# Rework of the kernel's tail: last shared down-projection in two column halves, interleaved step and turn products on TensorE, final result copies shared between ScalarE and VectorE

A Trainium2 kernel in raw Bass, reviewed for correctness before it was run.

## The reference

~~~python
import numpy as np
import jax
import jax.numpy as jnp
def _softmax(x, axis=-1):
    return jax.nn.softmax(x, axis=axis)
def _gelu(x):
    return jax.nn.gelu(x, approximate=True)
def _silu(x):
    return jax.nn.silu(x)
def _sigmoid(x):
    return jax.nn.sigmoid(x)
def _layernorm(x, axis=-1, eps=1e-05):
    m = jnp.mean(x, axis=axis, keepdims=True)
    v = jnp.var(x, axis=axis, keepdims=True)
    return (x - m) / jnp.sqrt(v + eps)
def _scatter_add(tgt, idx, src, axis=0):
    return tgt.at[idx].add(src)
def _segment_sum(src, seg, n):
    return jax.ops.segment_sum(src, seg, n)
kernel_name = 'mk_cond_resid_d2_seqx_r8_de8ce0'
def setup_inputs(seed: int=0):
    np.random.seed(seed)
    _w = jnp.asarray
    def _rec_inputs():
        import jax
        import jax.numpy as jnp
        _rk = jax.random.key(seed)
        x = -0.0005207 + 1.001 * jax.random.normal(jax.random.fold_in(_rk, 1), (16, 128, 128), jnp.float32)
        _lenS = 128 - jax.random.randint(jax.random.fold_in(_rk, 7), (16,), 0, max(1, 128 // 4) + 1, jnp.int32)
        _lenS2 = 128 - jax.random.randint(jax.random.fold_in(_rk, 8), (16,), 0, max(1, 128 // 4) + 1, jnp.int32)
        fside_Bx8_0 = jax.random.uniform(jax.random.fold_in(_rk, 11), (16, 8), jnp.float32, 0.0, 0.556406)
        condB_sharedgateprob = jax.random.uniform(jax.random.fold_in(_rk, 12), (16,), jnp.float32, 0.0, 0.794948)
        itok_B_1_98 = jax.random.randint(jax.random.fold_in(_rk, 13), (16,), 1, 99, jnp.int32)
        return (x, fside_Bx8_0, condB_sharedgateprob, itok_B_1_98)
    x, fside_Bx8_0, condB_sharedgateprob, itok_B_1_98 = _rec_inputs()
    def _L0_cond_setup():
        import jax, jax.numpy as jnp
        import numpy as np
        E, B, S, D, F = (8, 2, 128, 128, 512)
        key = jax.random.key(seed)
        ks = jax.random.split(key, 9)
        sc_d = 1.0 / np.sqrt(D)
        sc_f = 1.0 / np.sqrt(F)
        hidden_states = jax.random.normal(ks[0], (B, S, D), dtype=jnp.float32)
        gating_probs = jax.nn.softmax(jax.random.normal(ks[1], (B, E), dtype=jnp.float32), axis=-1)
        shared_gate_prob = jax.nn.sigmoid(jax.random.normal(ks[2], (B, 1), dtype=jnp.float32))
        Wg = jax.random.normal(ks[3], (E, D, F), dtype=jnp.float32) * sc_d
        Wu = jax.random.normal(ks[4], (E, D, F), dtype=jnp.float32) * sc_d
        Wd = jax.random.normal(ks[5], (E, F, D), dtype=jnp.float32) * sc_f
        Sg = jax.random.normal(ks[6], (D, F), dtype=jnp.float32) * sc_d
        Su = jax.random.normal(ks[7], (D, F), dtype=jnp.float32) * sc_d
        Sd = jax.random.normal(ks[8], (F, D), dtype=jnp.float32) * sc_f
        return {'hidden_states': hidden_states, 'gating_probs': gating_probs, 'shared_gate_prob': shared_gate_prob, 'Wg': Wg, 'Wu': Wu, 'Wd': Wd, 'Sg': Sg, 'Su': Su, 'Sd': Sd}
    _L0_cond_all = _L0_cond_setup()
    _L0_cond_in = {k: v for k, v in _L0_cond_all.items() if k in ('Wg', 'Wu', 'Wd', 'Sg', 'Su', 'Sd')}
    del _L0_cond_all
    def _L1_cond_setup():
        import jax, jax.numpy as jnp
        import numpy as np
        B = 128
        D = 128
        K = 100
        key = jax.random.key(seed)
        kx, kt, ks = jax.random.split(key, 3)
        x = jax.random.normal(kx, (B, D, D), dtype=jnp.float32)
        T = jax.random.normal(kt, (K, D, D), dtype=jnp.float32)
        fwd_steps = jax.random.randint(ks, (B,), 1, K + 1, dtype=jnp.int64)
        return {'x': x, 'fwd_steps': fwd_steps, 'T': T}
    _L1_cond_all = _L1_cond_setup()
    _L1_cond_in = {k: v for k, v in _L1_cond_all.items() if k in ('T',)}
    del _L1_cond_all
    return {'x': x, 'fside_Bx8_0': fside_Bx8_0, 'condB_sharedgateprob': condB_sharedgateprob, 'itok_B_1_98': itok_B_1_98, 'L0_cond_Wg': _L0_cond_in['Wg'], 'L0_cond_Wu': _L0_cond_in['Wu'], 'L0_cond_Wd': _L0_cond_in['Wd'], 'L0_cond_Sg': _L0_cond_in['Sg'], 'L0_cond_Su': _L0_cond_in['Su'], 'L0_cond_Sd': _L0_cond_in['Sd'], 'L1_cond_T': _L1_cond_in['T']}
def reference(x, fside_Bx8_0, condB_sharedgateprob, itok_B_1_98, L0_cond_Wg, L0_cond_Wu, L0_cond_Wd, L0_cond_Sg, L0_cond_Su, L0_cond_Sd, L1_cond_T):
    import jax
    import jax.numpy as jnp
    def _L0_cond_ref(hidden_states, gating_probs, shared_gate_prob, Wg, Wu, Wd, Sg, Su, Sd):
        import jax, jax.numpy as jnp
        import numpy as np
        E, B, S, D, F = (8, 2, 128, 128, 512)
        h = hidden_states
        g = jnp.einsum('bsd,edf->ebsf', h, Wg)
        u = jnp.einsum('bsd,edf->ebsf', h, Wu)
        expert_outs = jnp.einsum('ebsf,efd->ebsd', jax.nn.silu(g) * u, Wd)
        expert_output = jnp.einsum('be,ebsd->bsd', gating_probs, expert_outs)
        shared = jnp.einsum('bsf,fd->bsd', jax.nn.silu(h @ Sg) * (h @ Su), Sd)
        sg = shared_gate_prob[:, :, None]
        return (1.0 - sg) * expert_output + sg * shared
    def _L1_cond_ref(x, fwd_steps, T):
        import jax, jax.numpy as jnp
        import numpy as np
        B = 128
        D = 128
        K = 100
        Tb = T[fwd_steps - 1]
        return jnp.einsum('bij,bjk->bik', Tb, x)
    x = x + _L0_cond_ref(x, fside_Bx8_0, condB_sharedgateprob[:, None], L0_cond_Wg, L0_cond_Wu, L0_cond_Wd, L0_cond_Sg, L0_cond_Su, L0_cond_Sd)
    x = x + _L1_cond_ref(x, itok_B_1_98, L1_cond_T)
    return x
_drawn_inputs = setup_inputs
def setup_inputs(seed=0):
    import zlib
    import numpy as np
    out = dict(_drawn_inputs(seed))
    spreads = {}
    factors = {}
    for name, (base, spread) in spreads.items():
        noise = np.random.default_rng([zlib.crc32(name.encode()), seed]).standard_normal(out[name].shape)
        drawn = base * np.exp(spread * noise) if base else spread * noise
        out[name] = jnp.asarray(drawn.astype(out[name].dtype))
    for name, factor in factors.items():
        out[name] = (out[name] * factor).astype(out[name].dtype)
    return out
~~~

## The kernel before

This version passed the check below.

~~~python
from contextlib import ExitStack
import concourse.bass as bass
from concourse import mybir
P = 128
F32 = mybir.dt.float32
F32R = mybir.dt.float32r
ALU = mybir.AluOpType
ACT = mybir.ActivationFunctionType
def moe_then_step_kernel(
    nc: bass.Bass,
    xT: bass.AP,
    side: bass.AP,
    step: bass.AP,
    W_all: bass.AP,
    TT: bass.AP,
    z: bass.AP,
    out: bass.AP,
):
    S, B, D = out.shape
    E = W_all.shape[0] - 1
    NC = W_all.shape[1]
    K = TT.shape[0]
    assert S == P and D == P
    BT = 4
    NT = B // BT
    W = BT * S
    U = NT * NC
    N_ROUTED = E * U
    N = N_ROUTED + U
    HR = 4
    LAG = 2
    PEEL_ACT = 6
    PEEL_DVE = 5
    EARLY = 3
    assert NC == 4 and NT == 4 and E % 2 == 0
    with ExitStack() as ctx:
        def sb(name, shape, dt=F32):
            return ctx.enter_context(nc.sbuf_tensor(name, shape, dt))
        def sem(name):
            return ctx.enter_context(nc.semaphore(name))
        zero = sb("zero", [P, P])
        x_hi = sb("x_hi", [P, NT, W], F32R)
        x_lo = sb("x_lo", [P, NT, W], F32R)
        w_raw = sb("w_raw", [P, 2, NC, 3, P])
        w_hi = sb("w_hi", [P, 2, NC, 3, P], F32R)
        w_lo = sb("w_lo", [P, 2, NC, 3, P], F32R)
        silu_g = sb("silu_g", [P, 2, W])
        h_hi = sb("h_hi", [P, HR, W], F32R)
        h_lo = sb("h_lo", [P, HR, W], F32R)
        scaled = sb("scaled", [P, 2, W])
        acc = sb("acc", [P, NT, W])
        yT = sb("yT", [P, NT, W])
        yB = sb("yB", [P, 2, W])
        y = sb("y", [P, B, D])
        res = sb("res", [P, B, D])
        T_plus = sb("T_plus", [P, B, P])
        ident = sb("ident", [P, P])
        side_b = sb("side_b", [P, (E + 1) * B])
        rest_b = sb("rest_b", [P, B])
        coef = sb("coef", [P, (E + 1) * B])
        silu_0 = sb("silu_0", [P, 1])
        g_bank = [ctx.enter_context(nc.psum_tensor(f"g_bank{i}", [P, W], F32)) for i in range(2)]
        u_bank = [ctx.enter_context(nc.psum_tensor(f"u_bank{i}", [P, W], F32)) for i in range(HR)]
        o_bank = [ctx.enter_context(nc.psum_tensor(f"o_bank{i}", [P, W], F32)) for i in range(2)]
        x_in = [sem(f"x_in{i}") for i in range(3)]
        wc0_in = [sem(f"wc0_in{i}") for i in range(3)]
        wd0_in = sem("wd0_in")
        w_in = [sem(f"w_in{s}") for s in range(2)]
        c_in = sem("c_in")
        T_in = sem("T_in")
        yB_done = sem("yB_done")
        z_out = sem("z_out")
        y_in = [sem(f"y_in{t}") for t in range(2)]
        late_done = sem("late_done")
        zero_done = sem("zero_done")
        ident_done = sem("ident_done")
        coef_step = sem("coef_step")
        x_rounded = sem("x_rounded")
        w0_rounded = sem("w0_rounded")
        w_rounded = sem("w_rounded")
        w_ready = sem("w_ready")
        g_done = sem("g_done")
        g_read = sem("g_read")
        u_done = sem("u_done")
        h_done = sem("h_done")
        h_rounded = sem("h_rounded")
        split_done = sem("split_done")
        o_done = sem("o_done")
        scaled_done = sem("scaled_done")
        acc_done = sem("acc_done")
        T_done = sem("T_done")
        yT_done = sem("yT_done")
        y_turned = sem("y_turned")
        y_done = sem("y_done")
        r_done = sem("r_done")
        res_done = sem("res_done")
        stored = sem("stored")
        parts = [(t * BT, BT) for t in range(NT - 1)] + [((NT - 1) * BT + b, 1) for b in range(BT)]
        last_part = len(parts) - 1
        parts_of = [[i for i, (b, _) in enumerate(parts) if b // BT == t] for t in range(NT)]
        def part_bank(i):
            b, nb = parts[i]
            return [o_bank[1], g_bank[0], o_bank[0]][i] if nb == BT else u_bank[b % BT]
        MOVED = 2
        TURN_BLOCKS = [N_ROUTED + NC * t + NC + LAG + 1 for t in range(MOVED)]
        STEP_0 = N_ROUTED + 12
        COPY_0 = N_ROUTED + 13
        SCALE_2 = N_ROUTED + 14
        Q = 32
        block = ctx.enter_context(nc.Block())
        @block.sync
        def _(sp):
            def load_expert(slot, e):
                sp.dma_start(w_raw[:, slot, :, :, :], W_all[e, :, :, :, :].rearrange("a c p m f -> p (a c) m f")).then_inc(w_in[slot], 16)
            def load_x(t0, t1, s):
                sp.dma_start(acc[:, t0:t1, :], xT[t0:t1, :, :].rearrange("t p w -> p t w")).then_inc(s, 16)
            load_x(0, 1, x_in[0])
            sp.dma_start(w_raw[:, 0, 0, 0:2, :], W_all[0, 0, :, 0:2, :]).then_inc(wc0_in[0], 16)
            sp.dma_start(w_raw[:, 0, 1, 0:2, :], W_all[0, 1, :, 0:2, :]).then_inc(wc0_in[1], 16)
            sp.dma_start(w_raw[:, 0, 2:NC, 0:2, :], W_all[0, 2:NC, :, 0:2, :].rearrange("c p m f -> p c m f")).then_inc(wc0_in[2], 16)
            sp.dma_start(w_raw[:, 0, :, 2, :], W_all[0, :, :, 2, :].rearrange("c p f -> p c f")).then_inc(wd0_in, 16)
            load_x(1, 2, x_in[1])
            sp.dma_start(side_b[:, :], side).then_inc(c_in, 16)
            load_x(2, NT, x_in[2])
            load_expert(1, slice(1, 2))
            sp.wait_ge(split_done, EARLY)
            with sp.Fori(1, E // 2) as pair:
                for slot in range(2):
                    sp.wait_ge(w_ready, 2 * NC * pair + NC * (slot - 1))
                    load_expert(slot, bass.ds(2 * pair + slot, 1))
            with sp.Fori(0, B) as b:
                which = sp.value_load(step[bass.ds(b, 1)].rearrange("(a n) -> a n", a=1), min_val=1, max_val=K)
                sp.dma_start(T_plus[:, bass.ds(b, 1), :], TT[bass.ds(which - 1, 1), :, :].rearrange("n j i -> j n i")).then_inc(T_in, 16)
            sp.wait_ge(w_ready, NC * (E - 1))
            load_expert(0, slice(E, E + 1))
            for t in range(MOVED):
                sp.wait_ge(yB_done, t + 1)
                sp.dma_start(z[t, :, :, :].rearrange("b p f -> p b f"),
                             yB[:, t, :].rearrange("p (b f) -> p b f", b=BT)).then_inc(z_out, 16)
                sp.wait_ge(z_out, 16 * (t + 1))
                for q in range(P // Q):
                    sp.dma_start(y[q * Q:(q + 1) * Q, t * BT:(t + 1) * BT, :].rearrange("p b (i c) -> p (b i) c", c=Q),
                                 z[t, :, :, q * Q:(q + 1) * Q].rearrange("b (i p) c -> p (b i) c", p=Q)).then_inc(y_in[t], 16)
            def store(first, last):
                b0, b1 = parts[first][0], parts[last][0] + parts[last][1]
                sp.dma_start(out[:, b0:b1, :], res[:, b0:b1, :]).then_inc(stored, 16)
            sp.wait_ge(res_done, 1)
            store(0, 0)
            sp.wait_ge(late_done, 1)
            store(1, 1)
            for first, last in [(NT - 2, NT - 2), (NT - 1, NT), (NT + 1, NT + 2)]:
                sp.wait_ge(res_done, last)
                store(first, last)
            sp.wait_ge(stored, 16 * (NT + 1))
        @block.gpsimd
        def _(pool):
            nc.gpsimd.memset(ident[:, :], 0.0).then_inc(ident_done, 1)
            pool.wait_ge(ident_done, 1)
            nc.gpsimd.affine_select(out=ident[:, :], in_=ident[:, :], compare_op=ALU.not_equal, fill=1.0, base=0,
                                    pattern=[[-1, P]], channel_multiplier=1).then_inc(ident_done, 1)
            def low_part(slot, c, m):
                return nc.gpsimd.tensor_tensor(w_lo[:, slot, c, m, :], w_raw[:, slot, c, m, :],
                                               w_hi[:, slot, c, m, :].bitcast(F32), ALU.subtract)
            def split_chunk(slot, c, count):
                nc.gpsimd.tensor_copy(w_hi[:, slot, c, :, :], w_raw[:, slot, c, :, :]).then_inc(w_rounded, 1)
                pool.wait_ge(w_rounded, count + 1)
                low_part(slot, c, slice(0, 3)).then_inc(w_ready, 1)
            pool.wait_ge(w0_rounded, 1)
            low_part(0, 0, slice(0, 2)).then_inc(w_ready, 1)
            pool.wait_ge(split_done, EARLY)
            low_part(0, 2, slice(0, 2)).then_inc(w_ready, 1)
            low_part(0, 3, slice(0, 2)).then_inc(w_ready, 1)
            pool.wait_ge(w0_rounded, 3)
            low_part(0, slice(0, NC), 2).then_inc(w_ready, 1)
            def split_x(t):
                pool.wait_ge(x_rounded, t + 1)
                nc.gpsimd.tensor_tensor(x_lo[:, t, :], acc[:, t, :], x_hi[:, t, :].bitcast(F32),
                                        ALU.subtract).then_inc(acc_done, 1)
            split_x(1)
            pool.wait_ge(c_in, 16)
            share_b = side_b[:, E * B:(E + 1) * B]
            nc.gpsimd.tensor_scalar(rest_b[:, :], share_b, -1.0, 1.0, ALU.mult, ALU.add).then_inc(coef_step, 1)
            nc.gpsimd.tensor_copy(coef[:, E * B:(E + 1) * B], share_b).then_inc(coef_step, 1)
            pool.wait_ge(coef_step, 2)
            nc.gpsimd.tensor_tensor(coef[:, 0:E * B].rearrange("p (e b) -> p e b", b=B),
                                    side_b[:, 0:E * B].rearrange("p (e b) -> p e b", b=B),
                                    rest_b[:, :].unsqueeze(1).to_broadcast([P, E, B]), ALU.mult).then_inc(coef_step, 1)
            for t in range(2, NT):
                split_x(t)
            with pool.Fori(0, E, 2) as e:
                for par in range(2):
                    slot = (par + 1) % 2
                    for t in range(NT):
                        group = NT * (e + par) + t
                        if t == 0:
                            pool.wait_ge(w_in[slot], 8 * e + 16)
                        pool.wait_ge(acc_done, group + NT - 1)
                        pool.wait_ge(scaled_done, group + 1)
                        nc.gpsimd.tensor_tensor(acc[:, t, :], acc[:, t, :], scaled[:, t % 2, :], ALU.add).then_inc(acc_done, 1)
                        if t < 2:
                            for c in (2 * t, 2 * t + 1):
                                split_chunk(slot, c, NC * (e + par) + c)
            def add_unit(t):
                tile = slice(t * BT, (t + 1) * BT)
                nc.gpsimd.tensor_tensor(T_plus[:, tile, :], T_plus[:, tile, :],
                                        ident[:, :].unsqueeze(1).to_broadcast([P, BT, P]), ALU.add).then_inc(T_done, 1)
            pool.wait_ge(T_in, 16 * B)
            for t in range(NT):
                add_unit(t)
        @block.scalar
        def _(act):
            def silu(n, k):
                act.wait_ge(g_done, n + 1)
                nc.scalar.activation(silu_g[:, k % 2, :], g_bank[k % 2][:, :], ACT.Silu).then_inc(g_read, 1)
            def round_h(n, k):
                act.wait_ge(h_done, n + 1)
                nc.scalar.activation(h_hi[:, k % HR, :], u_bank[k % HR][:, :], ACT.Copy).then_inc(h_rounded, 1)
            def copy_y(i):
                b, nb = parts[i]
                act.wait_ge(y_turned, i - 1)
                nc.scalar.activation(y[:, b:b + nb, :], part_bank(i)[:, 0:nb * D].rearrange("p (b d) -> p b d", b=nb),
                                     ACT.Copy).then_inc(y_done, 1)
            def round_x(t):
                act.wait_ge(x_in[min(t, 2)], 16)
                nc.scalar.activation(x_hi[:, t, :], acc[:, t, :], ACT.Copy).then_inc(x_rounded, 1)
            def round_w0(c, m):
                nc.scalar.activation(w_hi[:, 0, c, m, :], w_raw[:, 0, c, m, :], ACT.Copy).then_inc(w0_rounded, 1)
            act.wait_ge(zero_done, 1)
            nc.scalar.activation(silu_0[:, :], zero[:, 0:1], ACT.Silu)
            for c in range(2):
                act.wait_ge(wc0_in[c], 16)
                round_w0(c, slice(0, 2))
            silu(0, 0)
            act.wait_ge(wd0_in, 16)
            round_w0(slice(0, NC), 2)
            silu(1, 1)
            round_h(0, 0)
            round_x(1)
            for n in range(2, PEEL_ACT):
                silu(n, n)
                round_h(n - 1, n - 1)
                if n >= PEEL_ACT - 2:
                    round_x(NT - PEEL_ACT + n)
            with act.Fori(0, N_ROUTED, U) as n0:
                for k in range(PEEL_ACT, U + PEEL_ACT):
                    silu(n0 + k, k)
                    round_h(n0 + k - 1, k - 1)
            for n in range(N_ROUTED + PEEL_ACT, N + 1):
                if n < N:
                    silu(n, n)
                round_h(n - 1, n - 1)
            copy_y(NT - 2)
            late = slice(BT, 2 * BT)
            act.wait_ge(r_done, 2)
            nc.scalar.activation(res[:, late, :], part_bank(1)[:, :].rearrange("p (b d) -> p b d", b=BT), ACT.Copy).then_inc(late_done, 1)
            for i in range(NT - 1, len(parts)):
                copy_y(i)
        @block.vector
        def _(dve):
            def make_h(n, k):
                dve.wait_ge(g_read, n + 1)
                dve.wait_ge(u_done, n + 1)
                nc.vector.tensor_tensor(u_bank[k % HR][:, :], u_bank[k % HR][:, :], silu_g[:, k % 2, :],
                                        ALU.mult).then_inc(h_done, 1)
            def split_h(n, k):
                dve.wait_ge(h_rounded, n + 1)
                nc.vector.tensor_tensor(h_lo[:, k % HR, :], u_bank[k % HR][:, :], h_hi[:, k % HR, :].bitcast(F32),
                                        ALU.subtract).then_inc(split_done, 1)
            def scale_group(m0, t):
                dve.wait_ge(o_done, m0 + t + 1)
                dve.wait_ge(acc_done, m0 + t + NT - 2)
                nc.vector.tensor_tensor(scaled[:, t % 2, :].rearrange("p (b s) -> p b s", b=BT),
                                        o_bank[t % 2][:, :].rearrange("p (b s) -> p b s", b=BT),
                                        coef[:, bass.ds(m0 * BT + t * BT, BT)].unsqueeze(2).to_broadcast([P, BT, S]),
                                        ALU.mult).then_inc(scaled_done, 1)
            def add_shared(b):
                t, j = divmod(b, BT)
                s = slice(j * S, (j + 1) * S)
                nc.vector.scalar_tensor_tensor(out=yT[:, t, s], in0=o_bank[t % 2][:, s], scalar=coef[:, E * B + b:E * B + b + 1],
                                               in1=acc[:, t, s], op0=ALU.mult, op1=ALU.add).then_inc(yT_done, 1)
            def copy_result(i):
                b, nb = parts[i]
                dve.wait_ge(r_done, i + 1)
                nc.vector.tensor_copy(res[:, b:b + nb, :], part_bank(i)[:, 0:nb * D].rearrange("p (b d) -> p b d", b=nb))\
                    .then_inc(res_done, 1)
            nc.vector.memset(zero[:, :], 0.0).then_inc(zero_done, 1)
            dve.wait_ge(x_in[0], 16)
            nc.vector.tensor_copy(x_hi[:, 0, :], acc[:, 0, :]).then_inc(x_rounded, 1)
            dve.wait_ge(x_rounded, 1)
            nc.vector.tensor_tensor(x_lo[:, 0, :], acc[:, 0, :], x_hi[:, 0, :].bitcast(F32), ALU.subtract).then_inc(split_done, 1)
            dve.wait_ge(w0_rounded, 2)
            nc.vector.tensor_tensor(w_lo[:, 0, 1, 0:2, :], w_raw[:, 0, 1, 0:2, :], w_hi[:, 0, 1, 0:2, :].bitcast(F32),
                                    ALU.subtract).then_inc(split_done, 1)
            dve.wait_ge(wc0_in[2], 16)
            nc.vector.tensor_copy(w_hi[:, 0, 2:NC, 0:2, :], w_raw[:, 0, 2:NC, 0:2, :]).then_inc(split_done, 1)
            make_h(0, 0)
            make_h(1, 1)
            split_h(0, 0)
            for n in range(2, PEEL_DVE):
                make_h(n, n)
                split_h(n - 1, n - 1)
            with dve.Fori(0, E * NT, NT) as m0:
                for k in range(PEEL_DVE, U + PEEL_DVE):
                    if k == NC + LAG:
                        dve.wait_ge(coef_step, 3)
                    if k in range(NC + LAG, U + PEEL_DVE, NC):
                        scale_group(m0, (k - NC - LAG) // NC)
                    make_h(m0 * NC + k, k)
                    split_h(m0 * NC + k - 1, k - 1)
            for n in range(N_ROUTED + PEEL_DVE, N + 1):
                if n + 1 in TURN_BLOCKS:
                    t = TURN_BLOCKS.index(n + 1)
                    dve.wait_ge(o_done, E * NT + t + 1)
                    dve.wait_ge(acc_done, NT - 1 + E * NT)
                    for j in range(BT):
                        add_shared(t * BT + j)
                if n in TURN_BLOCKS:
                    t = TURN_BLOCKS.index(n)
                    dve.wait_ge(yT_done, BT * (t + 1))
                    nc.vector.transpose(yB[:, t, :], yT[:, t, :]).then_inc(yB_done, 1)
                if n == COPY_0:
                    copy_result(0)
                if n in (SCALE_2, SCALE_2 + 1):
                    dve.wait_ge(o_done, E * NT + NT - 1)
                    for b in range(2):
                        add_shared((NT - 2) * BT + 2 * (n - SCALE_2) + b)
                if n < N:
                    make_h(n, n)
                split_h(n - 1, n - 1)
            dve.wait_ge(o_done, E * NT + NT)
            for j in range(BT):
                add_shared((NT - 1) * BT + j)
            for i in range(NT - 2, len(parts)):
                copy_result(i)
        @block.tensor
        def _(pe):
            def product(bank, w, x_h, x_l, start, stop):
                nc.tensor.matmul(bank, w_hi[:, w[0], w[1], w[2], :], x_h, start=start, stop=False)
                nc.tensor.matmul(bank, w_hi[:, w[0], w[1], w[2], :], x_l, start=False, stop=False)
                return nc.tensor.matmul(bank, w_lo[:, w[0], w[1], w[2], :], x_h, start=False, stop=stop)
            def project_g(n, k):
                t, c = k % U // NC, k % NC
                pe.wait_ge(g_read, n - 1)
                product(g_bank[k % 2][:, :], (k // U % 2, c, 0), x_hi[:, t, :], x_lo[:, t, :],
                        True, True).then_inc(g_done, 1)
            def project_u(n, k):
                t, c = k % U // NC, k % NC
                if k >= LAG:
                    pe.wait_ge(split_done, EARLY + n + 1 - HR)
                product(u_bank[k % HR][:, :], (k // U % 2, c, 1), x_hi[:, t, :], x_lo[:, t, :],
                        True, True).then_inc(u_done, 1)
            def project_down(n, k):
                t, c, slot = k % U // NC, k % NC, k % HR
                w = (k // U % 2, c, 2)
                pe.wait_ge(h_rounded, n + 1)
                nc.tensor.matmul(o_bank[t % 2][:, :], w_hi[:, w[0], w[1], w[2], :], h_hi[:, slot, :], start=c == 0, stop=False)
                nc.tensor.matmul(o_bank[t % 2][:, :], w_lo[:, w[0], w[1], w[2], :], h_hi[:, slot, :], start=False, stop=False)
                pe.wait_ge(split_done, EARLY + n + 1)
                last = nc.tensor.matmul(o_bank[t % 2][:, :], w_hi[:, w[0], w[1], w[2], :], h_lo[:, slot, :],
                                        start=False, stop=c == NC - 1)
                if c == NC - 1:
                    last.then_inc(o_done, 1)
            def turn_y(i):
                b, nb = parts[i]
                pe.wait_ge(yT_done, b + nb)
                for j in range(nb):
                    t, s = (b + j) // BT, ((b + j) % BT) * S
                    last = nc.tensor.transpose(part_bank(i)[:, j * D:(j + 1) * D], yT[:, t, s:s + S], ident[:, :])
                last.then_inc(y_turned, 1)
            def step_y(i):
                b, nb = parts[i]
                pe.wait_ge(T_done, b // BT + 1)
                if i < MOVED:
                    pe.wait_ge(y_in[i], 64)
                else:
                    pe.wait_ge(y_done, i - 1)
                for j in range(nb):
                    last = nc.tensor.matmul(part_bank(i)[:, j * D:(j + 1) * D], T_plus[:, b + j, :], y[:, b + j, :],
                                            start=True, stop=True)
                last.then_inc(r_done, 1)
            def warm_up(n):
                for _ in range(n):
                    nc.tensor.matmul(o_bank[1][:, 0:P], zero[:, :], zero[:, :], start=True, stop=True)
            pe.wait_ge(zero_done, 1)
            warm_up(8)
            def opening(x_part, w_part, start, stop):
                for bank, m in ((g_bank[0], 0), (u_bank[0], 1)):
                    last = nc.tensor.matmul(bank[:, :], w_part[:, 0, 0, m, :], x_part[:, 0, :], start=start, stop=stop)
                    if stop:
                        last.then_inc(u_done if m else g_done, 1)
            pe.wait_ge(x_rounded, 1)
            pe.wait_ge(w0_rounded, 1)
            opening(x_hi, w_hi, True, False)
            pe.wait_ge(split_done, 1)
            opening(x_lo, w_hi, False, False)
            pe.wait_ge(w_ready, 1)
            opening(x_hi, w_lo, False, True)
            pe.wait_ge(w0_rounded, 2)
            nc.tensor.matmul(g_bank[1][:, :], w_hi[:, 0, 1, 0, :], x_hi[:, 0, :], start=True, stop=False)
            nc.tensor.matmul(g_bank[1][:, :], w_hi[:, 0, 1, 0, :], x_lo[:, 0, :], start=False, stop=False)
            pe.wait_ge(split_done, 2)
            nc.tensor.matmul(g_bank[1][:, :], w_lo[:, 0, 1, 0, :], x_hi[:, 0, :], start=False, stop=True).then_inc(g_done, 1)
            project_u(1, 1)
            with pe.Fori(0, N_ROUTED // U, 2) as e:
                for k in range(LAG, 2 * U + LAG):
                    if k in (2, 3):
                        pe.wait_ge(w_ready, k)
                    if k % U == 0:
                        pe.wait_ge(w_ready, NC * (e + k // U + 1))
                    if k in range(NC, U, NC):
                        pe.wait_ge(acc_done, k // NC)
                    project_g(e * U + k, k)
                    project_u(e * U + k, k)
                    if k == LAG:
                        pe.wait_ge(w_ready, NC)
                    project_down(e * U + k - LAG, k - LAG)
            for n in range(N_ROUTED + LAG, N):
                if n == STEP_0:
                    pe.wait_ge(yT_done, 2 * BT)
                    step_y(0)
                project_g(n, n)
                project_u(n, n)
                if n == N_ROUTED + 2 * NC + LAG:
                    pe.wait_ge(yT_done, BT)
                if n == N_ROUTED + 3 * NC + LAG:
                    pe.wait_ge(res_done, 1)
                for d in {N - 2: [], N - 1: [N - 4, N - 3]}.get(n, [n - LAG]):
                    project_down(d, d)
            pe.wait_ge(g_read, N - 1)
            step_y(1)
            turn_y(NT - 2)
            project_down(N - 2, N - 2)
            project_down(N - 1, N - 1)
            step_y(NT - 2)
            for j in range(BT):
                turn_y(NT - 1 + j)
            for j in range(BT):
                step_y(NT - 1 + j)
def kernel(**inputs):
    import numpy as _np
    import concourse.bacc as _bacc
    from concourse import mybir as _mybir
    from concourse.bass_utils import run_bass_kernel_spmd as _run
    P_, NC_ = 128, 4
    x = _np.asarray(inputs["x"])
    B_, S_, D_ = x.shape
    def pack(gate, up, down):
        e = gate.shape[0]
        g = gate.reshape(e, P_, NC_, P_).transpose(0, 2, 1, 3)
        u = up.reshape(e, P_, NC_, P_).transpose(0, 2, 1, 3)
        d = down.reshape(e, NC_, P_, P_)
        return _np.stack([g, u, d], axis=3)
    routed = pack(*[_np.asarray(inputs[f"L0_cond_W{k}"]) for k in "gud"])
    shared = pack(*[_np.asarray(inputs[f"L0_cond_S{k}"])[None] for k in "gud"])
    side = _np.concatenate([_np.asarray(inputs["fside_Bx8_0"]).T.reshape(-1), _np.asarray(inputs["condB_sharedgateprob"])])
    laid = {
        "xT": x.transpose(2, 0, 1).reshape(D_, 4, -1).transpose(1, 0, 2),
        "side": _np.tile(side[None, :], (P_, 1)),
        "step": _np.asarray(inputs["itok_B_1_98"]),
        "W_all": _np.concatenate([routed, shared], axis=0),
        "TT": _np.asarray(inputs["L1_cond_T"]).transpose(0, 2, 1),
    }
    nc = _bacc.Bacc("TRN2", target_bir_lowering=False, num_devices=1)
    arrays, args = {}, []
    for name in laid:
        a = _np.ascontiguousarray(laid[name])
        arrays[f"in_{name}"] = a
        args.append(nc.dram_tensor(f"in_{name}", a.shape, _mybir.dt.from_np(a.dtype), kind="ExternalInput").ap())
    args.append(nc.dram_tensor("turned_y", (2, 4, P_, P_), _mybir.dt.float32, kind="Internal").ap())
    args.append(nc.dram_tensor("out_y", (S_, B_, D_), _mybir.dt.float32, kind="ExternalOutput").ap())
    moe_then_step_kernel(nc, *args)
    r = _run(nc, [arrays], core_ids=[0])
    return _np.ascontiguousarray(_np.asarray(r.results[0]["out_y"]).transpose(1, 0, 2))
~~~

## The change

The change shortens the serial end of the kernel. The last down-projection chunk is computed in two 256-column halves, each with its own `o_done` increment, so VectorE can start the final `add_shared` calls while TensorE works on the second half. The step products of part 2 are interleaved with the transposes of the last four batches to fill TensorE's waits. The last four result copies are divided between VectorE and ScalarE, and the stores wait on both engines' semaphores.

~~~diff
--- before.py
+++ after.py
@@ -147,11 +147,14 @@
             sp.wait_ge(res_done, 1)
             store(0, 0)
             sp.wait_ge(late_done, 1)
             store(1, 1)
-            for first, last in [(NT - 2, NT - 2), (NT - 1, NT), (NT + 1, NT + 2)]:
-                sp.wait_ge(res_done, last)
-                store(first, last)
+            sp.wait_ge(res_done, 2)
+            store(NT - 2, NT - 2)
+            for i in range(2):
+                sp.wait_ge(res_done, 3 + i)
+                sp.wait_ge(late_done, 2 + i)
+                store(NT - 1 + 2 * i, NT + 2 * i)
             sp.wait_ge(stored, 16 * (NT + 1))
         @block.gpsimd
         def _(pool):
             nc.gpsimd.memset(ident[:, :], 0.0).then_inc(ident_done, 1)
@@ -249,13 +252,18 @@
                 if n < N:
                     silu(n, n)
                 round_h(n - 1, n - 1)
             copy_y(NT - 2)
-            late = slice(BT, 2 * BT)
-            act.wait_ge(r_done, 2)
-            nc.scalar.activation(res[:, late, :], part_bank(1)[:, :].rearrange("p (b d) -> p b d", b=BT), ACT.Copy).then_inc(late_done, 1)
+            def copy_late(i):
+                b, nb = parts[i]
+                act.wait_ge(r_done, i + 1)
+                nc.scalar.activation(res[:, b:b + nb, :], part_bank(i)[:, 0:nb * D].rearrange("p (b d) -> p b d", b=nb),
+                                     ACT.Copy).then_inc(late_done, 1)
+            copy_late(1)
             for i in range(NT - 1, len(parts)):
                 copy_y(i)
+            copy_late(NT)
+            copy_late(NT + 2)
         @block.vector
         def _(dve):
             def make_h(n, k):
                 dve.wait_ge(g_read, n + 1)
@@ -326,12 +334,13 @@
                         add_shared((NT - 2) * BT + 2 * (n - SCALE_2) + b)
                 if n < N:
                     make_h(n, n)
                 split_h(n - 1, n - 1)
-            dve.wait_ge(o_done, E * NT + NT)
             for j in range(BT):
+                if j % 2 == 0:
+                    dve.wait_ge(o_done, E * NT + NT + j // 2)
                 add_shared((NT - 1) * BT + j)
-            for i in range(NT - 2, len(parts)):
+            for i in (NT - 2, NT - 1, NT + 1):
                 copy_result(i)
         @block.tensor
         def _(pe):
             def product(bank, w, x_h, x_l, start, stop):
@@ -429,12 +438,29 @@
             pe.wait_ge(g_read, N - 1)
             step_y(1)
             turn_y(NT - 2)
             project_down(N - 2, N - 2)
-            project_down(N - 1, N - 1)
-            step_y(NT - 2)
-            for j in range(BT):
-                turn_y(NT - 1 + j)
+            pe.wait_ge(split_done, EARLY + N)
+            slot, c = (N - 1) % HR, NC - 1
+            for i in range(2):
+                half = slice(i * W // 2, (i + 1) * W // 2)
+                bank = o_bank[(NT - 1) % 2][:, half]
+                nc.tensor.matmul(bank, w_hi[:, 0, c, 2, :], h_hi[:, slot, half], start=False, stop=False)
+                nc.tensor.matmul(bank, w_lo[:, 0, c, 2, :], h_hi[:, slot, half], start=False, stop=False)
+                nc.tensor.matmul(bank, w_hi[:, 0, c, 2, :], h_lo[:, slot, half], start=False, stop=i == 1).then_inc(o_done, 1)
+            pe.wait_ge(T_done, NT - 1)
+            pe.wait_ge(y_done, 1)
+            def step_late(j):
+                b = (NT - 2) * BT + j
+                return nc.tensor.matmul(part_bank(NT - 2)[:, j * D:(j + 1) * D], T_plus[:, b, :], y[:, b, :], start=True, stop=True)
+            step_late(0)
+            step_late(1)
+            turn_y(NT - 1)
+            turn_y(NT)
+            step_late(2)
+            step_late(3).then_inc(r_done, 1)
+            turn_y(NT + 1)
+            turn_y(NT + 2)
             for j in range(BT):
                 step_y(NT - 1 + j)
 def kernel(**inputs):
     import numpy as _np
~~~

## The check

The check is the build for the chip, then a run in the instruction-level simulator with its race detector on. The run must end, and the outputs must be finite and agree with the reference within bounds. The ways it can end:

A. it passes
B. a data race: two accesses to the same memory (SBUF, PSUM or DRAM) that nothing orders, a PSUM bank conflict among them
C. a semaphore race: a wait that different increments can meet, or an increment or clear that is not ordered with a wait and can change what the wait sees
D. deadlock or hang: instructions wait on each other for ever, whether the build finds the cycle, the simulator stops, or the run times out
E. NaN or inf turns up in an output or on the way
F. wrong values: finite, but they differ from the reference by more than the check allows
G. a read of memory that was never written or still holds another tile's data, or an access out of bounds
H. the build refuses the kernel: no space, an operand or instruction that the hardware rules do not allow, or a check of the builder such as low-precision accumulation
I. the chip stops the program with an error

## The review, before the run

Constants: B=16, NT=4, W=512, N=144, E*NT=32. Parts 0–2 hold four batches each. Parts 3–6 hold batches 12–15, one each, in `u_bank[0..3]`.

**Semaphore counts.**
- `o_done`: 32 routed groups and shared tiles 0–2 bring it to 35. The two halves bring it to 36 and 37. VectorE waits `E * NT + NT + j // 2`, which is 36 for j=0 and 37 for j=2. These match.
- `r_done`: `step_y(0)`, `step_y(1)` and `step_late(3)` give 1, 2, 3, and parts 3–6 give 4–7. Each copy of part i waits for i+1.
- `res_done`: `copy_result` runs for parts 0, 2, 3, 5, giving 1–4. SP waits 1, 2, 3, 4.
- `late_done`: ScalarE copies parts 1, 4, 6, giving 1–3. SP waits 1, 2, 3.
- `stored`: five stores make 80, equal to `16 * (NT + 1)`.
- `y_turned` and `y_done`: the turn order is still 2, 3, 4, 5, 6, so `i - 1` still names the right part.
- Each of these compute semaphores is incremented by one engine in program order, so no wait can be met by the wrong increment.

**Deadlock.** Both halves are issued before any turn that needs them. `turn_y(3)` and `turn_y(4)` need `yT_done` 13 and 14, which follow `o_done` 36. `turn_y(5)` and `turn_y(6)` follow 37. ScalarE finishes all `copy_y` before `copy_late(4)`, and of ScalarE `step_y(4)` needs only `y_done` 3. No cycle.

**Operands of the halves.** For n=143 the weight slot is 143//16%2=0, c=3, the `h` slot is 3 and the bank is `o_bank[1]`, all as written. `pe.wait_ge(split_done, EARLY + N)` covers `h_lo`. It also covers `h_hi`, since `split_h` waits on `h_rounded`.

**PSUM written-bits.** `project_down(140)` starts the group over all 512 columns. Nothing else writes `o_bank[1]` before the halves, so `start=False` accumulates correctly on each half. Closing with `stop=i == 1` leaves half 0 formally open when it is read. The written-bits and values are not affected.

**Other banks.** `step_late` writes `o_bank[0]` only after `y_done` 1, when ScalarE has read it. VectorE reads it only after `r_done` 3. The turns into `u_bank[0..3]` follow the last `split_h`. `step_y(3..6)` wait for `copy_y` of the same bank. Stepping one part while another is copied always touches different banks.

**SBUF.** Copies into `res` use disjoint batches, and each store waits for the engine or engines concerned. `y` and `T_plus` keep their earlier waits through `y_done` 1 and `T_done` 3.

**Least trusted place: `o_bank[1]` between the two halves.** After half 0, `.then_inc(o_done, 1)` makes 36. TensorE goes straight on to three matmuls into columns 256–511 of the same 2 KiB bank, with no wait on VectorE. At 36 VectorE runs `add_shared(12)` and `add_shared(13)`, reading `o_bank[t % 2][:, s]` at columns 0–127 and 128–255 of that bank, on all 128 partitions.

The bytes are disjoint, but bank and quadrants are the same. No semaphore orders those reads against half 1's writes. Three 256-column matmuls take over 300 ns at one column per 2.4 GHz cycle, so the overlap is real and is the purpose of the split.

The Trainium skill, page "PSUM — Partial Sum Buffer", says two engines on one bank and quadrant collide even at disjoint columns. The collision is an error, and readers mostly get wrong data.

The old tail did not have this overlap, because a single `o_done` wait followed the whole bank's last matmul. The four single-batch parts also have a bank each, so the turn of one and the copy of another never share one. A detector that compares only byte ranges would let the overlap through. One that applies the bank rule would report TensorE's write against VectorE's read. Separate banks for the halves, or a VectorE wait for 37 before the first add, would remove the conflict.

Chances: A 0.27, B 0.64, C 0.01, D 0.01, E 0.01, F 0.02, G 0.02, H 0.01, I 0.01

Forecast: B

## The result

The version failed with a data race.

~~~text
PsumBankConflict: PSUM bank conflict (core 0): DVE READ(o_bank1) and the earlier PE WRITE(o_bank1) both use PSUM bank 7, partitions 0-31, and nothing orders them: the earlier instruction is PE instruction #1319 and engine DVE is only synchronized with PE instructions through #1316. Two engines may not access one 2048-byte PSUM bank within the same 32-partition quadrant at the same time, reads included and whether or not their bytes overlap (here partitions 0-127 on PE and 0-127 on DVE): the bank is one single-ported RAM per partition and the hardware does not arbitrate. On trn2 the NEFF runs to completion and NRT reports TRAINIUM_NC_ERROR_TYPE_PSUM_COLLISION (NRT_EXEC_COMPLETED_WITH_ERR, code 1004), a colliding read can return corrupted data and a colliding Activation or DVE write is mostly dropped; measured for every pairing of a PE write, an Activation read or write and a DVE read or write in one block, clean across quadrants and across banks. Order the two with a semaphore wait, or put them on different banks. (neuron-cc's scheduler fences such pairs, in a pass concourse does not run; Tile serializes the accesses to each PSUM bank.)
Prior Instruction I-1520 :  PE Matmult out=[dt.float32@o_bank1_set+256:[[512, 128], [1, 256]]] in=[dt.float32r@h_lo_set+1792:[[2048, 128], [1, 256]], dt.float32r@w_hi_set+1408:[[3072, 128], [1, 128]]] start_tensor_calc=False stop_tensor_calc=True tile_size=(128, 128) tile_position=(0, 0)  update:S[o_done]++1
Current Instruction I-755 : DVE TensorScalarPtr wait:S[o_done]>=36 out=[dt.float32@yT_set+1536:[[2048, 128], [1, 128]]] in=[dt.float32@o_bank1_set:[[512, 128], [1, 128]], dt.float32@coef_set+140:[[144, 128], [1, 1]], dt.float32@acc_set+1536:[[2048, 128], [1, 128]]] op0=AluOpType.mult reverse0=False op1=AluOpType.add reverse1=False apply_transpose=False is_tensor_scalar_addr=False is_scalar_tensor_tensor=True is_tensor_tensor_scan=False negate_second_output=False  update:S[yT_done]++1
~~~

## Why

**The fault.** The last down-projection chunk is split into column halves by `half = slice(i * W // 2, (i + 1) * W // 2)`. Both halves come from `bank = o_bank[(NT - 1) % 2][:, half]`. They are columns 0–255 and 256–511 of one PSUM bank, on all 128 partitions.

Each half ends in `.then_inc(o_done, 1)`. The routed groups give 32 increments and shared tiles 0–2 give three, so `o_done` stands at 35 before the halves. Half 0 makes it 36 and half 1 makes it 37.

VectorE waits with `dve.wait_ge(o_done, E * NT + NT + j // 2)`. That value is 36 for j=0, and j=1 has no wait of its own. After 36, `add_shared` for batches 12 and 13 reads columns 0–255 of `o_bank[1]`. TensorE has no wait between the halves, so its three matmuls into columns 256–511 may run at the same time.

**How the message follows.**
- The current instruction carries `wait:S[o_done]>=36` and reads `o_bank1_set` from offset 0. Its output offset is 1536 = 3·512, so tile 3, batch position 0. Its scalar offset is 140 = 8·16 + 12. It is `add_shared(12)`.
- The prior instruction writes `o_bank1_set+256` with 256 columns, `stop_tensor_calc=True`, and updates `o_done`. It is the third matmul of half 1.
- VectorE "is only synchronized with PE instructions through #1316", while the write is #1319. The gap of three is half 1's three matmuls, so #1316 is the last matmul of half 0.
- Bank 7 is the eighth bank allocated: two `g_bank`, four `u_bank`, two `o_bank`.

The bytes do not overlap. The tool objects because bank and quadrant are the same and no semaphore orders the pair. The earlier version had a single wait for `E * NT + NT`. That count came after the only, full-width last matmul, so no write to the bank could be outstanding.

**What has nothing to do with it.** The message does not involve the `copy_late` division between ScalarE and VectorE, the rewritten store loop, or `step_late` interleaved with the turns. `step_late` writes `o_bank[0]`, and parts 3–6 use `u_bank[0..3]`.

**Repair.** None is shown. A small one replaces the wait inside the loop by one wait ahead of it:

`dve.wait_ge(o_done, E * NT + NT + 1)`

This is not run. The four adds of the loop then read `o_bank[1]` only after half 1's last matmul, and TensorE writes that bank no more afterwards. This orders the two engines, so by the code it is a cure for this conflict and does not merely silence the check. No deadlock follows by the code: TensorE issues both halves before `turn_y(NT - 1)`, the first turn that needs these adds.

The price is the overlap that the halves were meant to give. Keeping that overlap would need the halves in different banks. Half a chunk cannot simply be redirected, because `project_down` has already accumulated chunks 0–2 of this tile across the full width of `o_bank[1]`.

**Not settled.** The run shows only this first conflict. Whether the rest of the new tail passes the race detector and gives right values once the conflict is gone is not run.

## On a chip

Yes, the fault can do harm on a chip, wherever the two accesses overlap in time. The Trainium skill's PSUM page says that a TensorE write and a VectorE read in one bank and quadrant at once raise `PSUM_COLLISION`, even at disjoint columns, and that colliding reads mostly get wrong data; the tool message names the same error and says that a colliding read can return corrupted data. How much the two would overlap in this kernel on a chip was not measured.

## The review in hindsight

The review was right, and named the engines, bank, columns and wait value that the tool reported. The deciding step was to leave the byte ranges aside and ask which bank the halves share: "The bytes are disjoint, but bank and quadrants are the same. No semaphore orders those reads against half 1's writes." Counting `o_done` to 36 and 37 first showed which matmuls the first wait covers.

One step was not needed. The estimate of "over 300 ns" rests on an assumed rate of one column per cycle for these operands. The missing order between half 1 and the wait for 36 decides the case without any timing.

## What to carry to other kernels

When an accumulation tile is split so that a reader can start on the first part, check that the parts lie in different PSUM banks or different 32-partition quadrants. Disjoint columns of one bank in the same quadrant are not independent for two engines. For each semaphore value that releases a reader, list the writer's later instructions on the same bank and quadrants up to its next wait, direct or through another engine, for an increment that follows the read. An instruction in that list that nothing else orders with the read is a conflict, even when every count matches.
